# Two-layer masked graph transformer: attention over adjacency, then GELU feed-forward

A Trainium2 kernel in raw Bass, and a series of changes to it. Each change is traced through the code, then its result is given.

Each of two layers runs three phases separated by `phase_barrier`: normalisation with the QKV projection, attention, and output projection with feed-forward. In attention the tensor engine interleaves an A half, which scores a block of 512 queries so that the vector engine can find row maxima, with a B half, which recomputes the previous block's scores minus those maxima. The scalar engine exponentiates pairs of B scores into the four slots of `p_buf`, the pool engine masks some heads in place, and `gather_v` multiplies each quad of four heads by the values, accumulating in `ps_o`. The sync engine feeds `q_t`, `q_a`, `adj_in`, `xt` and `o_in` by DMA. Ordering rests on hand-counted semaphores, many of which start at a credit such as `ONE` or `CREDIT_PV`.

## The inputs

The reference program's inputs, by name, type and shape:

~~~text
x: float32 [4096, 128]
adj: int32 [4096, 4096]
L0_gnn_w_qkv: float32 [128, 384]
L0_gnn_w_proj: float32 [128, 128]
L0_gnn_b_proj: float32 [128]
L0_gnn_w1: float32 [128, 512]
L0_gnn_b1: float32 [512]
L0_gnn_w2: float32 [512, 128]
L0_gnn_b2: float32 [128]
L0_gnn_g1: float32 [128]
L0_gnn_be1: float32 [128]
L0_gnn_g2: float32 [128]
L0_gnn_be2: float32 [128]
L1_gnn_w_qkv: float32 [128, 384]
L1_gnn_w_proj: float32 [128, 128]
L1_gnn_b_proj: float32 [128]
L1_gnn_w1: float32 [128, 512]
L1_gnn_b1: float32 [512]
L1_gnn_w2: float32 [512, 128]
L1_gnn_b2: float32 [128]
L1_gnn_g1: float32 [128]
L1_gnn_be1: float32 [128]
L1_gnn_g2: float32 [128]
L1_gnn_be2: float32 [128]
~~~

## The kernel

This version passes the check below.

~~~python
from contextlib import ExitStack
import concourse.bass as bass
from concourse import mybir
ALU = mybir.AluOpType
ACT = mybir.ActivationFunctionType
F32 = mybir.dt.float32
BF16 = mybir.dt.bfloat16
I32 = mybir.dt.int32
P = 128
N = 4096
HEADS, HD = 8, 16
FF = 512
LAYERS = 2
EPS = 1e-5
SCALE = HD ** -0.5
TILE = 512
NB = N // TILE
NS = TILE // P
MT = N // P
MB = N // TILE
STEPS = MT // NS
CHUNK = 1024
NC = N // CHUNK
PARTS = 3
KROWS = 2 * PARTS * HD
MROWS = PARTS * HEADS
MASKED = -(2.0 ** 100)
LOWEST = -3e38
SPILLS = 2
P_SLOTS = 4
LAG = 2
POOL_OPS = ((0, 2), (2, 1), (4, 2))
POOL_HEADS = [h + i for h, n in POOL_OPS for i in range(n)]
Q_PAIRS = (1, 0, 2)
K_PAIRS = (1, 2, 0)
C_QKV, C_PROJ, C_W1, C_W2 = 0, 384, 512, 1024
C_BP, C_B2, C_G1 = 1536, 1664, 1792
C_BE1, C_G2, C_BE2, C_B1 = 1793, 1794, 1795, 1796
WCOLS = 1800
NAMES = ("w_qkv", "w_proj", "b_proj", "w1", "b1", "w2", "b2", "g1", "be1", "g2", "be2")
def gnn_kernel(nc, x, adj, weights, ident, ident_f, head_rows, out):
    ctx = ExitStack()
    with ctx:
        def sb(name, shape, dt):
            return ctx.enter_context(nc.sbuf_tensor(name, shape, dt))
        def sem(name):
            return ctx.enter_context(nc.semaphore(name))
        q_dram = nc.dram_tensor("q_parts_dram", (NB, KROWS, NS, HEADS, P), BF16, kind="Internal").ap()
        o_dram = nc.dram_tensor("attn_dram", (NB, P, 2, TILE), F32, kind="Internal").ap()
        w_dram = nc.dram_tensor("weights_dram", (LAYERS, P, WCOLS), F32, kind="Internal").ap()
        idb = sb("idb", [P, P], BF16)
        idf = sb("idf", [P, P], F32)
        zeros = sb("zeros", [P, 32], BF16)
        minus_half = sb("minus_half", [P, NS], F32)
        head_sel = sb("head_sel", [P, HEADS], F32)
        k_t = sb("k_t", [P, HEADS, N], BF16)
        v_sb = sb("v_sb", [P, MT, HEADS, HD], F32)
        q_t = sb("q_t", [P, 2, NS, HEADS, P], BF16)
        q_a = sb("q_a", [KROWS, 2, HEADS, P], BF16)
        adj_in = sb("adj_in", [P, 2, CHUNK], I32)
        mask_n = sb("mask_n", [P, 2, CHUNK], BF16)
        arena = sb("arena", [P, 2 * MT, TILE], BF16)
        mask_t = arena
        p_buf = sb("p_buf", [P, P_SLOTS, 4, TILE], F32)
        mask01 = sb("mask01", [P, 2, TILE], I32)
        spill = sb("spill", [P, SPILLS, TILE], BF16)
        v_cur = sb("v_cur", [P, 2, HEADS, 32], F32)
        rmax = sb("rmax", [P, HEADS], F32)
        rlast = sb("rlast", [P, HEADS], F32)
        neg = sb("neg", [P, (NS + 1) * HEADS], F32)
        neg_p = sb("neg_p", [P, NS, PARTS, HEADS], BF16)
        flat = arena[:].rearrange("p a b -> p (a b)")
        at = [0]
        def carve(cols, dt):
            width = 2 if dt == F32 else 1
            a = flat[:, at[0]:at[0] + cols * width]
            at[0] += cols * width
            return a.bitcast(F32) if dt == F32 else a
        wts = carve(WCOLS, F32)
        xt = carve(NS * P, F32).rearrange("p (t c) -> p t c", t=NS)
        xn = carve(NS * P, F32).rearrange("p (t c) -> p t c", t=NS)
        xn_t = carve(TILE, F32)
        stats = carve(NS * 6, F32).rearrange("p (t c) -> p t c", t=NS)
        mv = carve(NS * 2, F32).rearrange("p (t c) -> p t c", t=NS)
        ve = carve(NS, F32)
        rstd = carve(NS, F32)
        parts = carve(NS * 2 * HEADS * (PARTS + 1) * HD, BF16).rearrange("p (g a d) -> p g a d", a=PARTS + 1, d=HD)
        rest = carve(NS * 2 * HEADS * HD, F32).rearrange("p (g d) -> p g d", d=HD)
        q_out = carve(NS * HEADS * P, BF16).rearrange("p (t h c) -> p t h c", t=NS, h=HEADS)
        o_in = carve(2 * TILE, F32).rearrange("p (a c) -> p a c", a=2)
        rsum = carve(NS * HEADS, F32)
        attn = carve(NS * P, F32)
        attn_t = carve(TILE, F32)
        x2 = carve(NS * P, F32)
        x3 = carve(NS * P, F32)
        g_t = carve(4 * TILE, F32).rearrange("p (f c) -> p f c", f=4)
        o_sb = sb("o_sb", [P, 2, TILE], F32)
        PS = ctx.enter_context(nc.psum_tensor("PS", [P, 8, TILE], F32))
        ps_b, ps_o, ps_a = PS[:, 0:4, :], PS[:, 4:6, :], PS[:, 6:8, :]
        w_loaded, w_packed, w_here = sem("w_loaded"), sem("w_packed"), sem("w_here")
        x_copied = sem("x_copied")
        set_up = sem("set_up")
        phase_end = sem("phase_end")
        seen = sem("seen")
        x_loaded, var_ready, rstd_ready = sem("x_loaded"), sem("var_ready"), sem("rstd_ready")
        xn_ready, xn_turned, xn_kept = sem("xn_ready"), sem("xn_turned"), sem("xn_kept")
        qkv_ready, v_kept, parts_ready = sem("qkv_ready"), sem("v_kept"), sem("parts_ready")
        qk_turned, qk_kept_act, qk_kept_dve, q_stored = (
            sem("qk_turned"), sem("qk_kept_act"), sem("qk_kept_dve"), sem("q_stored"))
        qt_loaded, qa_loaded = sem("qt_loaded"), sem("qa_loaded")
        adj_loaded = [sem("adj_loaded_0"), sem("adj_loaded_1")]
        mask_made, mask_turned, mask_kept = sem("mask_made"), sem("mask_turned"), sem("mask_kept")
        a_scored, a_maxed = sem("a_scored"), sem("a_maxed")
        neg_set = sem("neg_set")
        neg_ready, neg_turned, neg_kept_act, neg_kept_dve = (
            sem("neg_ready"), sem("neg_turned"), sem("neg_kept_act"), sem("neg_kept_dve"))
        b_scored, b_exped, pv_done, v_set = sem("b_scored"), sem("b_exped"), sem("pv_done"), sem("v_set")
        mask01_made, p_masked = sem("mask01_made"), sem("p_masked")
        o_kept_act, o_kept_dve, o_stored = sem("o_kept_act"), sem("o_kept_dve"), sem("o_stored")
        o_loaded, o_turned, attn_ready = sem("o_loaded"), sem("o_turned"), sem("attn_ready")
        attn_turned, attn_kept, proj_ready = sem("attn_turned"), sem("attn_kept"), sem("proj_ready")
        hid_ready, gelu_done, ff_ready, x3_ready, out_stored = (
            sem("hid_ready"), sem("gelu_done"), sem("ff_ready"), sem("x3_ready"), sem("out_stored"))
        A_BLOCKS = MB * HEADS
        B_PAIRS = STEPS * 4
        B_QUADS = STEPS * 2
        CREDIT_SCORED, CREDIT_MAXED = 2 * A_BLOCKS, 3
        CREDIT_MASK = 2
        CREDIT_EXPED, CREDIT_PV, CREDIT_KEPT = 2, NS * B_QUADS + 1, 2
        B_MASKS = STEPS - 1
        B_POOLED = B_MASKS * len(POOL_OPS)
        ONE = 1
        from_one = {
            "sp": (q_stored, qt_loaded, qa_loaded, out_stored),
            "pool": (p_masked,),
            "pe": (qkv_ready, qk_turned, xn_turned, neg_turned, proj_ready, hid_ready, ff_ready, attn_turned),
            "act": (neg_kept_act, xn_kept, v_kept, qk_kept_act, o_kept_act, o_stored, gelu_done),
            "dve": (neg_kept_dve, neg_set, xn_ready, parts_ready, qk_kept_dve, o_kept_dve, attn_ready, x3_ready),
        }
        def phase_barrier(eng, L, n):
            eng.drain().then_inc(phase_end, 1)
            eng.wait_ge(phase_end, (L * 3 + (n + 1)) * 5)
            eng.sem_inc(seen, 1)
        ring = []
        for step in range(STEPS):
            ring += [("b", 4 * step), ("b", 4 * step + 1)]
            if step % 2 == 1:
                ring.append(("m", step // 2))
            ring += [("b", 4 * step + 2), ("b", 4 * step + 3)]
        assert len(ring) % 2 == 0
        slot_of = {use: i % 2 for i, use in enumerate(ring)}
        def slot_before(use, a, b):
            there = [u for u in ring if slot_of[u] == slot_of[use] and (b if u[0] == "b" else a)]
            i = there.index(use)
            return there[i - 1], i == 0
        def keep_turned(copy, g, i):
            bank = PS[0:KROWS, 6 + i % 2, :].bitcast(BF16)
            if i < 4:
                return copy(q_out[0:KROWS, :, 2 * i:2 * i + 2, :].rearrange("p t h c -> p h t c"),
                            bank.rearrange("p (h t c) -> p h t c", h=2, t=NS))
            return copy(k_t[0:KROWS, 2 * i - 8:2 * i - 6, bass.ds(g * TILE, TILE)],
                        bank.rearrange("p (h c) -> p h c", h=2))
        def keep_neg(copy, nb, i):
            src = ps_a[KROWS:KROWS + MROWS, i % 2, 0:TILE // 2].bitcast(BF16).rearrange("p (t a c) -> p t a c", t=NS, a=1)
            dst = q_t[KROWS:KROWS + MROWS, bass.ds(nb % 2, 1), :, 2 * i:2 * i + 2, :].rearrange("p a t h c -> p (a t) h c")
            return copy(dst, src.broadcast_to([MROWS, NS, 2, P]))
        block = ctx.enter_context(nc.Block())
        @block.sync
        def _(sp):
            for s in from_one["sp"]:
                sp.sem_inc(s, ONE)
            for l in range(LAYERS):
                w = weights[l]
                wd = w_dram[l]
                col = lambda a: a.rearrange("(p a) -> p a", a=1)
                row = lambda a: a.rearrange("(a p) -> a p", a=1).broadcast_to([P, P])
                sp.dma_start(wd[:, C_QKV:C_PROJ], w["w_qkv"]).then_inc(w_packed, 16)
                sp.dma_start(wd[:, C_PROJ:C_W1], w["w_proj"]).then_inc(w_packed, 16)
                sp.dma_start(wd[:, C_W1:C_W2], w["w1"]).then_inc(w_packed, 16)
                sp.dma_start(wd[:, C_W2:C_BP].rearrange("p (f c) -> p f c", f=4),
                             w["w2"].rearrange("(f p) c -> p f c", p=P)).then_inc(w_packed, 16)
                sp.dma_start(wd[:, C_BP:C_B2], row(w["b_proj"])).then_inc(w_packed, 16)
                sp.dma_start(wd[:, C_B2:C_G1], row(w["b2"])).then_inc(w_packed, 16)
                sp.dma_start(wd[:, C_G1:C_G1 + 1], col(w["g1"]), allow_slow_non_contiguous=True).then_inc(w_packed, 16)
                sp.dma_start(wd[:, C_BE1:C_BE1 + 1], col(w["be1"]), allow_slow_non_contiguous=True).then_inc(w_packed, 16)
                sp.dma_start(wd[:, C_G2:C_G2 + 1], col(w["g2"]), allow_slow_non_contiguous=True).then_inc(w_packed, 16)
                sp.dma_start(wd[:, C_BE2:C_BE2 + 1], col(w["be2"]), allow_slow_non_contiguous=True).then_inc(w_packed, 16)
                sp.dma_start(wd[:, C_B1:C_B1 + 4], w["b1"].rearrange("(f p) -> p f", p=P),
                             allow_slow_non_contiguous=True).then_inc(w_packed, 16)
            sp.dma_start(out.rearrange("(a b) c -> a (b c)", a=P), x.rearrange("(a b) c -> a (b c)", a=P)).then_inc(x_copied, 16)
            sp.wait_ge(w_packed, 16 * 11 * LAYERS)
            sp.wait_ge(x_copied, 16)
            def x_rows(g):
                return out[bass.ds(g * TILE, TILE), :].rearrange("(t p) c -> p t c", p=P)
            def load_adj(i, c):
                sp.dma_start(adj_in[:, c % 2, :], adj[bass.ds(i * P, P), c * CHUNK:(c + 1) * CHUNK]).then_inc(adj_loaded[c % 2], 16)
            load_adj(0, 0)
            with sp.Fori(0, LAYERS) as L:
                sp.dma_start(wts, w_dram[bass.ds(L, 1)].rearrange("a p c -> (a p) c")).then_inc(w_here, 16)
                with sp.Fori(0, NB) as g:
                    sp.wait_ge(xn_ready, (L * 2) * NB + g + ONE)
                    sp.dma_start(xt, x_rows(g)).then_inc(x_loaded, 16)
                    sp.wait_ge(qk_kept_act, (L * NB + g) * 4 + 2 + ONE)
                    sp.wait_ge(qk_kept_dve, (L * NB + g) * 4 + 2 + ONE)
                    sp.dma_start(q_dram[bass.ds(g, 1)].rearrange("a r t h c -> (a r) (t h c)"),
                                 q_out[0:KROWS].rearrange("p t h c -> p (t h c)")).then_inc(q_stored, 16)
                sp.wait_ge(q_stored, (L + 1) * NB * 16 + ONE)
                sp.sem_inc(seen, 1)
                phase_barrier(sp, L, 0)
                def load_sub_block(nb, q):
                    ia = (L * NB + nb) * NS + q
                    sp.wait_ge(a_scored, ia * A_BLOCKS + (CREDIT_SCORED - A_BLOCKS))
                    sp.sem_inc(seen, 1)
                    sp.wait_ge(qa_loaded, ia * 16 + ONE)
                    sp.dma_start(q_a[:, bass.ds(q % 2, 1)].rearrange("p a h c -> p (a h c)"),
                                 q_dram[bass.ds(nb, 1), :, bass.ds(q, 1)].rearrange("a r t h c -> (a r) (t h c)")).then_inc(qa_loaded, 16)
                    for c in range(1, NC):
                        sp.wait_ge(mask_made, ia * NC + (c - 1 + CREDIT_MASK))
                        load_adj(nb * NS + q, c)
                    sp.wait_ge(mask_made, ia * NC + (NC - 1 + CREDIT_MASK))
                    load_adj((nb * NS + q + 1) % (NB * NS), 0)
                with sp.Fori(0, NB) as nb:
                    with sp.Fori(0, 1) as q:
                        load_sub_block(nb, q)
                    sp.wait_ge(pv_done, (L * NB + nb) * (NS * B_QUADS) + ONE)
                    sp.sem_inc(seen, 1)
                    sp.wait_ge(qt_loaded, (L * NB + nb) * 16 + ONE)
                    sp.sem_inc(seen, 1)
                    sp.dma_start(q_t[0:KROWS, bass.ds(nb % 2, 1)].rearrange("p a t h c -> p (a t h c)"),
                                 q_dram[bass.ds(nb, 1)].rearrange("a r t h c -> (a r) (t h c)")).then_inc(qt_loaded, 16)
                    with sp.Fori(1, NS) as q:
                        load_sub_block(nb, q)
                phase_barrier(sp, L, 1)
                sp.dma_start(wts, w_dram[bass.ds(L, 1)].rearrange("a p c -> (a p) c")).then_inc(w_here, 16)
                with sp.Fori(0, NB) as g:
                    sp.wait_ge(xn_ready, (L * 2 + 1) * NB + g + ONE)
                    sp.dma_start(xt, x_rows(g)).then_inc(x_loaded, 16)
                    sp.dma_start(o_in, o_dram[bass.ds(g, 1)].rearrange("a p b c -> (a p) b c")).then_inc(o_loaded, 16)
                    sp.wait_ge(x3_ready, L * NB + g + 1 + ONE)
                    sp.dma_start(x_rows(g), x3.rearrange("p (t c) -> p t c", t=NS)).then_inc(out_stored, 16)
                sp.wait_ge(out_stored, (L + 1) * NB * 16 + ONE)
                sp.sem_inc(seen, 1)
                phase_barrier(sp, L, 2)
        @block.tensor
        def _(pe):
            for s in from_one["pe"]:
                pe.sem_inc(s, ONE)
            pe.sem_inc(a_scored, CREDIT_SCORED)
            pe.sem_inc(mask_turned, CREDIT_MASK)
            pe.sem_inc(pv_done, CREDIT_PV)
            pe.wait_ge(set_up, 5)
            def turn_normed(gx):
                pe.wait_ge(xn_ready, gx + 1 + ONE)
                pe.wait_ge(xn_kept, gx + ONE)
                for t in range(NS):
                    mm = pe.transpose(PS[:, 0, t * P:(t + 1) * P], xn[:, t, :], idf[:])
                mm.then_inc(xn_turned, 1)
            def project(L):
                with pe.Fori(0, NB) as g:
                    gi, gx = L * NB + g, L * 2 * NB + g
                    turn_normed(gx)
                    pe.wait_ge(xn_kept, gx + 1 + ONE)
                    pe.wait_ge(v_kept, gi + ONE)
                    pe.wait_ge(parts_ready, gi + ONE)
                    for t in range(NS):
                        mm = pe.matmul(PS[:, 1 + t, 0:384], xn_t[:, t * P:(t + 1) * P], wts[:, C_QKV:C_PROJ],
                                       start=True, stop=True)
                    mm.then_inc(qkv_ready, 1)
                    pe.wait_ge(parts_ready, gi + 1 + ONE)
                    for i in range(HEADS):
                        kept = qk_kept_dve if i % 2 else qk_kept_act
                        pe.wait_ge(kept, gi * 4 + i // 2 + ONE)
                        bank = PS[:, 6 + i % 2, :].bitcast(BF16)
                        for j in range(2):
                            hk = 2 * i + j
                            for r, first in enumerate(Q_PAIRS if hk < HEADS else K_PAIRS):
                                for t in range(NS):
                                    pair = parts[:, t * 2 * HEADS + hk, first:first + 2, :].rearrange("p a d -> p (a d)")
                                    mm = pe.transpose(bank[32 * r:32 * r + 32, (j * NS + t) * P:(j * NS + t + 1) * P],
                                                      pair, idb[:])
                        mm.then_inc(qk_turned, 1)
            def ring_slot(ia, ib, use, a, b):
                (kind, n), wrapped = slot_before(use, a, b)
                if kind == "b":
                    pe.wait_ge(b_exped, ib * B_PAIRS + (n + 1 - (B_PAIRS if wrapped else 0) + CREDIT_EXPED))
                else:
                    pe.wait_ge(mask_kept, ia * NC + (n + 1 - (NC if wrapped else 0) + CREDIT_KEPT))
                return 2 * slot_of[use]
            def score_a(ia, jb, nb, q, mb, h):
                k = mb * HEADS + h
                pe.wait_ge(a_maxed, ia * A_BLOCKS + (k - 1 + CREDIT_MAXED))
                if k < 2 and nb is not None:
                    pe.wait_ge(neg_kept_dve if k else neg_kept_act, jb * 2 + (2 + ONE))
                pe.matmul(ps_a[:, k % 2, :], q_a[:, bass.ds(q % 2, 1), h, :].rearrange("p a c -> p (a c)"),
                          k_t[0:KROWS, h, mb * TILE:(mb + 1) * TILE], start=True, stop=True).then_inc(a_scored, 1)
            def turn_mask(ia, ib, c, a, b):
                bank = ps_b[:, ring_slot(ia, ib, ("m", c), a, b), :].bitcast(BF16)
                pe.wait_ge(mask_made, ia * NC + (c + 1 + CREDIT_MASK))
                for i in range(CHUNK // P):
                    mm = pe.transpose(bank[:, i * P:(i + 1) * P], mask_n[:, c % 2, i * P:(i + 1) * P], idb[:])
                mm.then_inc(mask_turned, 1)
            def score_b(ia, ib, jb, nb, q, s, h, a):
                use = ("b", s * 4 + h // 2)
                if h % 2 == 0:
                    ring_slot(ia, ib, use, a, True)
                    if s == 0:
                        pe.wait_ge(neg_kept_dve if h % 4 else neg_kept_act, jb * 2 + (h // 4 + 1 + ONE))
                bank = ps_b[:, 2 * slot_of[use] + h % 2, :]
                masked = s < B_MASKS and h in POOL_HEADS
                mm = pe.matmul(bank, k_t[0:KROWS + MROWS, h, bass.ds(q * (STEPS * P) + s * P, P)],
                               q_t[0:KROWS + MROWS, bass.ds(nb % 2, 1), :, h, :], start=True, stop=masked)
                if not masked:
                    mm = pe.matmul(bank, idb[:], mask_t[:, bass.ds((nb % 2) * MT + q * STEPS + s, 1), :].rearrange("p a c -> p (a c)"),
                                   start=False, stop=True)
                if h % 2 == 1:
                    mm.then_inc(b_scored, 1)
            def gather_v(ib, t):
                s, quad = t // 2, t % 2
                pe.wait_ge(b_exped, ib * B_PAIRS + (2 * t + 2 + CREDIT_EXPED))
                if s < B_MASKS:
                    pe.wait_ge(p_masked, ib * B_POOLED + (len(POOL_OPS) * s + 2 + quad + ONE))
                if quad == 0:
                    pe.wait_ge(v_set, ib * STEPS + (s + 1))
                for j in range(4):
                    mm = pe.matmul(ps_o[32 * j:32 * j + 32, quad, :], v_cur[:, s % 2, 4 * quad + j, :],
                                   p_buf[:, t % P_SLOTS, j, :], start=False, stop=False, skip_group_check=True)
                mm.then_inc(pv_done, 1)
            def body(ia, ib, jb, nb, q, a, b):
                if a:
                    pe.wait_ge(qa_loaded, ia * 16 + 16 + ONE)
                for s in range(STEPS):
                    for quad in range(2):
                        if a and quad == 1 and s % 2 == 1:
                            turn_mask(ia, ib, s // 2, a, b)
                        t = 2 * s + quad
                        order = ["a0", "b0", "b1", "a1", "b2", "a2", "b3", "a3", "g0"]
                        if t == B_QUADS - 1:
                            order = ["a0", "b0", "b1", "a1", "b2", "b3", "g0", "a2", "g1", "a3", "g2"]
                        for kind, j in order:
                            if kind == "a" and a:
                                score_a(ia, jb, nb, q, s, 4 * quad + int(j))
                            if kind == "b" and b:
                                score_b(ia, ib, jb, nb, q, s, 4 * quad + int(j), a)
                            if kind == "g" and b and t >= LAG:
                                gather_v(ib, t - LAG + int(j))
            def turn_neg(ja):
                pe.wait_ge(neg_ready, ja + 1)
                for i in range(2):
                    bank = ps_a[:, i, :].bitcast(BF16)
                    for t in range(NS):
                        mm = pe.transpose(bank[KROWS:KROWS + MROWS, t * P:(t + 1) * P],
                                          neg_p[:, t, :, :].rearrange("p a h -> p (a h)"), idb[:])
                mm.then_inc(neg_turned, 1)
            def start_b(jb):
                pe.wait_ge(qt_loaded, jb * 16 + 16 + ONE)
                pe.wait_ge(mask_kept, jb * NS * NC + (NS * NC + CREDIT_KEPT))
                pe.wait_ge(o_kept_act, jb + ONE)
                pe.wait_ge(o_kept_dve, jb + ONE)
                for h in range(HEADS):
                    j = h % 4
                    pe.matmul(ps_o[32 * j:32 * j + 32, h // 4, :], zeros[:], k_t[:, 0, 0:TILE],
                              start=True, stop=False, skip_group_check=True)
            def attend(L):
                with pe.Fori(0, NS) as q:
                    body(L * NB * NS + q, None, None, None, q, True, False)
                turn_neg(L * NB)
                with pe.Fori(0, NB - 1) as nb:
                    start_b(L * NB + nb)
                    with pe.Fori(0, NS) as q:
                        ib = (L * NB + nb) * NS + q
                        body(ib + NS, ib, L * NB + nb, nb, q, True, True)
                    turn_neg(L * NB + nb + 1)
                start_b(L * NB + (NB - 1))
                with pe.Fori(0, NS) as q:
                    body(None, (L * NB + (NB - 1)) * NS + q, L * NB + (NB - 1), NB - 1, q, False, True)
            def feed_forward(L):
                with pe.Fori(0, NB) as g:
                    gi, gx = L * NB + g, (L * 2 + 1) * NB + g
                    pe.wait_ge(o_loaded, gi * 16 + 16)
                    pe.wait_ge(attn_ready, gi + ONE)
                    for t in range(NS):
                        for half in range(2):
                            i = 2 * t + half
                            mm = pe.transpose(PS[:, i // 4, (i % 4) * P:(i % 4 + 1) * P],
                                              o_in[:, half, t * P:(t + 1) * P], idf[:])
                    mm.then_inc(o_turned, 1)
                    pe.wait_ge(attn_ready, gi + 1 + ONE)
                    for t in range(NS):
                        mm = pe.transpose(PS[:, 2, t * P:(t + 1) * P], attn[:, t * P:(t + 1) * P], idf[:])
                    mm.then_inc(attn_turned, 1)
                    pe.wait_ge(attn_kept, gi + 1)
                    pe.wait_ge(x3_ready, gi + ONE)
                    for t in range(NS):
                        mm = pe.matmul(PS[:, 3, t * P:(t + 1) * P], attn_t[:, t * P:(t + 1) * P],
                                       wts[:, C_PROJ:C_W1], start=True, stop=True)
                    mm.then_inc(proj_ready, 1)
                    turn_normed(gx)
                    pe.wait_ge(xn_kept, gx + 1 + ONE)
                    pe.wait_ge(gelu_done, gi * 4 + ONE)
                    for f in range(4):
                        pe.matmul(PS[:, 4 + f, :], wts[:, C_W1 + f * P:C_W1 + (f + 1) * P], xn_t,
                                  start=True, stop=True).then_inc(hid_ready, 1)
                    pe.wait_ge(gelu_done, gi * 4 + 4 + ONE)
                    for t in range(NS):
                        for f in range(4):
                            mm = pe.matmul(PS[:, 3, t * P:(t + 1) * P], g_t[:, f, t * P:(t + 1) * P],
                                           wts[:, C_W2 + f * P:C_W2 + (f + 1) * P], start=f == 0, stop=f == 3)
                    mm.then_inc(ff_ready, 1)
            with pe.Fori(0, LAYERS) as L:
                pe.wait_ge(w_here, L * 32 + 16)
                pe.sem_inc(seen, 1)
                project(L)
                phase_barrier(pe, L, 0)
                attend(L)
                phase_barrier(pe, L, 1)
                pe.wait_ge(w_here, L * 32 + 32)
                pe.sem_inc(seen, 1)
                feed_forward(L)
                phase_barrier(pe, L, 2)
        @block.scalar
        def _(act):
            for s in from_one["act"]:
                act.sem_inc(s, ONE)
            act.sem_inc(b_exped, CREDIT_EXPED)
            act.sem_inc(mask_kept, CREDIT_KEPT)
            act.dma_start(idb[:], ident).then_inc(w_loaded, 16)
            act.dma_start(idf[:], ident_f).then_inc(w_loaded, 16)
            act.dma_start(head_sel[KROWS:P, :], head_rows).then_inc(w_loaded, 16)
            act.wait_ge(w_loaded, 48)
            act.drain().then_inc(set_up, 1)
            def keep_normed(gx, scale_col, bias_col):
                act.wait_ge(xn_turned, gx + 1 + ONE)
                nc.scalar.activation(xn_t, PS[:, 0, :], ACT.Identity, bias=wts[:, bias_col:bias_col + 1],
                                     scale=wts[:, scale_col:scale_col + 1]).then_inc(xn_kept, 1)
            def project(L):
                with act.Fori(0, NB) as g:
                    gi, gx = L * NB + g, L * 2 * NB + g
                    act.wait_ge(qkv_ready, gi + ONE)
                    keep_normed(gx, C_G1, C_BE1)
                    act.wait_ge(qkv_ready, gi + 1 + ONE)
                    nc.scalar.activation(v_sb[:, bass.ds(g * NS, NS)].rearrange("p t h d -> p t (h d)"),
                                         PS[:, 1:5, 256:384], ACT.Copy).then_inc(v_kept, 1)
                    act.wait_ge(q_stored, gi * 16 + ONE)
                    for i in range(0, HEADS, 2):
                        act.wait_ge(qk_turned, gi * 8 + (i + 1) + ONE)
                        keep_turned(nc.scalar.copy, g, i).then_inc(qk_kept_act, 1)
            def exp_pair(ib, pair):
                t, j = pair // 2, 2 * (pair % 2)
                slot = 2 * slot_of[("b", pair)]
                act.wait_ge(b_scored, ib * B_PAIRS + (pair + 1))
                if j == 0:
                    act.wait_ge(pv_done, ib * B_QUADS + (t - P_SLOTS + 1 + CREDIT_PV))
                nc.scalar.activation(p_buf[:, t % P_SLOTS, j:j + 2, :], ps_b[:, slot:slot + 2, :],
                                     ACT.Exp, scale=SCALE).then_inc(b_exped, 1)
            def keep_mask(ia, nb, q, c):
                act.wait_ge(mask_turned, ia * NC + (c + 1 + CREDIT_MASK))
                n = CHUNK // P
                nc.scalar.activation(mask_t[:, bass.ds((nb % 2) * MT + c * n, n), bass.ds(q * P, P)],
                                     ps_b[:, 2 * slot_of[("m", c)], :].bitcast(BF16).rearrange("p (m c) -> p m c", m=n),
                                     ACT.Copy).then_inc(mask_kept, 1)
            def make_mask01(ib, nb, q, s):
                act.wait_ge(p_masked, ib * B_POOLED + (len(POOL_OPS) * max(s - 1, 0) + ONE))
                nc.scalar.activation(mask01[:, s % 2, :],
                                     mask_t[:, bass.ds((nb % 2) * MT + q * STEPS + s, 1), :].rearrange("p a c -> p (a c)"),
                                     ACT.Copy, bias=1.0, scale=-1.0 / MASKED).then_inc(mask01_made, 1)
            def set_v(ib, q, s):
                act.wait_ge(pv_done, ib * B_QUADS + (2 * s - 2 + CREDIT_PV))
                nc.scalar.activation(v_cur[:, s % 2, :, 0:HD],
                                     v_sb[:, bass.ds(q * STEPS + s, 1), :, :].rearrange("p a h d -> p (a h) d"),
                                     ACT.Copy).then_inc(v_set, 1)
            def body(ia, ib, nba, nb, q, a, b):
                if b:
                    make_mask01(ib, nb, q, 0)
                for s in range(STEPS):
                    for k in range(4):
                        if a and s % 2 == 1 and k == 2:
                            keep_mask(ia, nba, q, s // 2)
                        if b:
                            exp_pair(ib, 4 * s + k)
                            if k == 0 and s + 1 < B_MASKS:
                                make_mask01(ib, nb, q, s + 1)
                            if k == 1:
                                set_v(ib, q, s)
            def keep_negs(ja, nb):
                act.wait_ge(neg_turned, ja + 1 + ONE)
                for i in (0, 2):
                    keep_neg(nc.scalar.copy, nb, i).then_inc(neg_kept_act, 1)
            def store_o(jb, nb):
                act.wait_ge(pv_done, jb * (NS * B_QUADS) + (NS * B_QUADS + CREDIT_PV))
                act.wait_ge(o_stored, jb * 16 + ONE)
                nc.scalar.copy(o_sb[:, 0, :], ps_o[:, 0, :]).then_inc(o_kept_act, 1)
                act.wait_ge(o_kept_act, jb + 1 + ONE)
                act.wait_ge(o_kept_dve, jb + 1 + ONE)
                act.dma_start(o_dram[bass.ds(nb, 1)].rearrange("a p b c -> (a p) (b c)"),
                              o_sb[:].rearrange("p b c -> p (b c)")).then_inc(o_stored, 16)
            def attend(L):
                with act.Fori(0, NS) as q:
                    body(L * NB * NS + q, None, 0, None, q, True, False)
                keep_negs(L * NB, 0)
                with act.Fori(0, NB - 1) as nb:
                    with act.Fori(0, NS) as q:
                        ib = (L * NB + nb) * NS + q
                        body(ib + NS, ib, nb + 1, nb, q, True, True)
                    store_o(L * NB + nb, nb)
                    keep_negs(L * NB + nb + 1, nb + 1)
                with act.Fori(0, NS) as q:
                    body(None, (L * NB + (NB - 1)) * NS + q, None, NB - 1, q, False, True)
                store_o(L * NB + (NB - 1), NB - 1)
                act.wait_ge(o_stored, (L + 1) * NB * 16 + ONE)
                act.sem_inc(seen, 1)
            def feed_forward(L):
                with act.Fori(0, NB) as g:
                    gi, gx = L * NB + g, (L * 2 + 1) * NB + g
                    act.wait_ge(attn_turned, gi + 1 + ONE)
                    act.wait_ge(proj_ready, gi + ONE)
                    nc.scalar.copy(attn_t, PS[:, 2, :]).then_inc(attn_kept, 1)
                    act.wait_ge(hid_ready, gi * 4 + ONE)
                    keep_normed(gx, C_G2, C_BE2)
                    act.wait_ge(ff_ready, gi + ONE)
                    for f in range(4):
                        act.wait_ge(hid_ready, gi * 4 + (f + 1) + ONE)
                        nc.scalar.activation(g_t[:, f, :], PS[:, 4 + f, :], ACT.Gelu_apprx_tanh,
                                             bias=wts[:, C_B1 + f:C_B1 + f + 1]).then_inc(gelu_done, 1)
            with act.Fori(0, LAYERS) as L:
                act.wait_ge(w_here, L * 32 + 16)
                project(L)
                phase_barrier(act, L, 0)
                attend(L)
                phase_barrier(act, L, 1)
                act.wait_ge(w_here, L * 32 + 32)
                feed_forward(L)
                phase_barrier(act, L, 2)
        @block.vector
        def _(dve):
            for s in from_one["dve"]:
                dve.sem_inc(s, ONE)
            dve.sem_inc(a_maxed, CREDIT_MAXED)
            dve.sem_inc(mask_made, CREDIT_MASK)
            def until(s, value):
                dve.wait_ge(s, value)
                dve.sem_inc(seen, 1)
            dve.memset(zeros[:], 0.0)
            dve.memset(minus_half[:], -0.5)
            dve.memset(v_cur[:], 0.0)
            dve.memset(rlast[:], 0.0)
            dve.drain()
            dve.memset(v_cur[:, :, :, HD:HD + 1], 1.0)
            dve.memset(k_t[KROWS:P, :, :], 1.0)
            dve.drain()
            dve.wait_ge(w_loaded, 48)
            for h in range(HEADS):
                dve.tensor_scalar(k_t[KROWS:P, h, :], k_t[KROWS:P, h, :], head_sel[KROWS:P, h:h + 1], None, ALU.mult)
            dve.drain().then_inc(set_up, 4)
            def norm(src, gx):
                for t in range(NS):
                    dve.bn_stats(stats[:, t, :], src[:, t, :])
                dve.drain()
                for t in range(NS):
                    last = dve.bn_aggr(mv[:, t, :], stats[:, t, :])
                last.then_inc(var_ready, 1)
                until(rstd_ready, gx + 1)
                until(xn_turned, gx + ONE)
                for t in range(NS):
                    last = dve.tensor_scalar(xn[:, t, :], src[:, t, :], mv[:, t, 0:1], rstd[:, t:t + 1],
                                             ALU.subtract, ALU.mult)
                last.then_inc(xn_ready, 1)
            def project(L):
                with dve.Fori(0, NB) as g:
                    gi, gx = L * NB + g, L * 2 * NB + g
                    until(x_loaded, gx * 16 + 16)
                    norm(xt, gx)
                    until(v_kept, gi + 1 + ONE)
                    until(qk_turned, gi * 8 + ONE)
                    qk = PS[:, 1:5, 0:256].rearrange("p t (g d) -> p t g d", d=HD)
                    p4 = parts.rearrange("p (t g) a d -> p t g a d", t=NS)
                    r4 = rest.rearrange("p (t g) d -> p t g d", t=NS)
                    dve.tensor_copy(p4[:, :, :, 0, :], qk)
                    dve.drain()
                    dve.tensor_tensor(r4, qk, p4[:, :, :, 0, :], ALU.subtract)
                    dve.tensor_copy(parts[:, :, 1, :], parts[:, :, 0, :])
                    dve.drain()
                    dve.tensor_copy(parts[:, :, 2, :], rest)
                    dve.drain()
                    dve.tensor_tensor(parts[:, :, 3, :], rest, parts[:, :, 2, :], ALU.subtract).then_inc(parts_ready, 1)
                    until(q_stored, gi * 16 + ONE)
                    for i in range(1, HEADS, 2):
                        until(qk_turned, gi * 8 + (i + 1) + ONE)
                        keep_turned(dve.tensor_copy, g, i).then_inc(qk_kept_dve, 1)
            def make_mask(ia, c, first=False):
                until(adj_loaded[c % 2], ia * (NC // 2 * 16) + (c // 2 + 1) * 16)
                until(mask_turned, ia * NC + (c - 1 + CREDIT_MASK))
                if not first:
                    until(a_maxed, ia * A_BLOCKS + (2 * HEADS * (c - 1) + CREDIT_MAXED))
                dve.tensor_scalar(mask_n[:, c % 2, :], adj_in[:, c % 2, :], 0.0, MASKED,
                                  ALU.is_equal, ALU.mult).then_inc(mask_made, 1)
            def keep_max(ia, q):
                until(a_maxed, ia * A_BLOCKS + CREDIT_MAXED)
                dve.tensor_scalar(neg[:, bass.ds(q * HEADS, HEADS)], rlast[:], -1.0, None, ALU.mult).then_inc(neg_set, 1)
            def body(ia, q, jn):
                for mb in range(MB):
                    c = mb // 2
                    if mb % 2 == 0:
                        until(mask_made, ia * NC + (c + 1 + CREDIT_MASK))
                    for h in range(HEADS):
                        k = mb * HEADS + h
                        if mb == 0 and h == 4:
                            keep_max(ia, q)
                        if mb % 2 == 1 and h == 4:
                            make_mask(ia + (c + 1) // NC, (c + 1) % NC)
                        if mb == MB - 1 and h == 0:
                            until(neg_set, jn + (1 + ONE))
                        until(a_maxed, ia * A_BLOCKS + (k + 1 - SPILLS + CREDIT_MAXED))
                        until(a_scored, ia * A_BLOCKS + (k + 1 + CREDIT_SCORED))
                        first = LOWEST if mb == 0 else rmax[:, h:h + 1]
                        into = rlast if mb == MB - 1 else rmax
                        dve.tensor_tensor_reduce(spill[:, k % SPILLS, :], ps_a[:, k % 2, :],
                                                 mask_n[:, c % 2, (mb % 2) * TILE:(mb % 2 + 1) * TILE],
                                                 1.0, first, ALU.add, ALU.max, into[:, h:h + 1]).then_inc(a_maxed, 1)
            def sub_blocks(ja, nb):
                with dve.Fori(0, NS) as q:
                    body(ja * NS + q, q, ja * (NS + 1) + q)
                keep_max((ja + 1) * NS, NS)
                until(neg_set, ja * (NS + 1) + (NS + 1 + ONE))
                split_neg(ja, nb)
            def split_neg(ja, nb):
                n3 = neg[:, HEADS:].rearrange("p (t h) -> p t h", t=NS)
                until(neg_turned, ja + ONE)
                dve.tensor_copy(neg_p[:, :, 0, :], n3)
                dve.drain()
                dve.tensor_tensor(n3, n3, neg_p[:, :, 0, :], ALU.subtract)
                dve.drain()
                dve.tensor_copy(neg_p[:, :, 1, :], n3)
                dve.drain()
                dve.tensor_tensor(neg_p[:, :, 2, :], n3, neg_p[:, :, 1, :], ALU.subtract).then_inc(neg_ready, 1)
            def keep_negs(ja, nb):
                until(neg_turned, ja + 1 + ONE)
                for i in (1, 3):
                    keep_neg(dve.tensor_copy, nb, i).then_inc(neg_kept_dve, 1)
            def keep_o(jb):
                until(pv_done, jb * (NS * B_QUADS) + (NS * B_QUADS + CREDIT_PV))
                until(o_stored, jb * 16 + ONE)
                dve.tensor_copy(o_sb[:, 1, :], ps_o[:, 1, :]).then_inc(o_kept_dve, 1)
            def attend(L):
                sub_blocks(L * NB, 0)
                keep_negs(L * NB, 0)
                with dve.Fori(0, NB - 1) as nb:
                    sub_blocks(L * NB + nb + 1, nb + 1)
                    keep_o(L * NB + nb)
                    keep_negs(L * NB + nb + 1, nb + 1)
                keep_o(L * NB + (NB - 1))
            def feed_forward(L):
                with dve.Fori(0, NB) as g:
                    gi, gx = L * NB + g, (L * 2 + 1) * NB + g
                    until(o_turned, gi + 1)
                    rows = PS[:, 0:2, :].rearrange("p b (g d) -> p (b g) d", d=32)
                    sums = rsum.rearrange("p (g d) -> p g d", d=1)
                    dve.reciprocal(sums, rows[:, :, HD:HD + 1])
                    dve.drain()
                    until(attn_turned, gi + ONE)
                    dve.tensor_tensor(attn.rearrange("p (g d) -> p g d", d=HD), rows[:, :, 0:HD],
                                      sums.broadcast_to([P, NS * HEADS, HD]), ALU.mult).then_inc(attn_ready, 1)
                    until(x_loaded, gx * 16 + 16)
                    bp = wts[:, C_BP:C_B2].rearrange("p (a c) -> p a c", a=1).broadcast_to([P, NS, P])
                    b2 = wts[:, C_B2:C_G1].rearrange("p (a c) -> p a c", a=1).broadcast_to([P, NS, P])
                    x2v = x2.rearrange("p (t c) -> p t c", t=NS)
                    dve.tensor_tensor(x2v, xt, bp, ALU.add)
                    dve.drain()
                    until(proj_ready, gi + 1 + ONE)
                    dve.tensor_tensor(x2, PS[:, 3, :], x2, ALU.add)
                    dve.drain()
                    norm(x2v, gx)
                    dve.drain()
                    dve.tensor_tensor(x2v, x2v, b2, ALU.add)
                    dve.drain()
                    until(ff_ready, gi + 1 + ONE)
                    until(out_stored, gi * 16 + ONE)
                    dve.tensor_tensor(x3, PS[:, 3, :], x2, ALU.add).then_inc(x3_ready, 1)
            make_mask(0, 0, first=True)
            with dve.Fori(0, LAYERS) as L:
                until(w_here, L * 32 + 16)
                project(L)
                phase_barrier(dve, L, 0)
                attend(L)
                phase_barrier(dve, L, 1)
                until(w_here, L * 32 + 32)
                feed_forward(L)
                phase_barrier(dve, L, 2)
        @block.gpsimd
        def _(pool):
            for s in from_one["pool"]:
                pool.sem_inc(s, ONE)
            pool.wait_ge(set_up, 5)
            def rstds(gx0):
                with pool.Fori(0, NB) as g:
                    pool.wait_ge(var_ready, gx0 + g + 1)
                    pool.sem_inc(seen, 1)
                    pool.tensor_scalar(ve, mv[:, :, 1], EPS, None, ALU.add)
                    pool.drain()
                    pool.tensor_tensor(rstd, ve, minus_half[:], ALU.pow).then_inc(rstd_ready, 1)
            def masks(L):
                with pool.Fori(0, NB) as nb:
                    with pool.Fori(0, NS) as q:
                        ib = (L * NB + nb) * NS + q
                        for s in range(B_MASKS):
                            for i, (h, n) in enumerate(POOL_OPS):
                                t, j = 2 * s + h // 4, h % 4
                                if i == 0:
                                    pool.wait_ge(mask01_made, ib * B_MASKS + (s + 1))
                                    pool.sem_inc(seen, 1)
                                pool.wait_ge(b_exped, ib * B_PAIRS + (4 * s + h // 2 + 1 + CREDIT_EXPED))
                                p = p_buf[:, t % P_SLOTS, j:j + n, :].bitcast(I32)
                                pool.tensor_tensor(p, p, mask01[:, s % 2, :].rearrange("p (a c) -> p a c", a=1).broadcast_to([P, n, TILE]),
                                                   ALU.mult).then_inc(p_masked, 1)
            with pool.Fori(0, LAYERS) as L:
                rstds(L * 2 * NB)
                phase_barrier(pool, L, 0)
                masks(L)
                phase_barrier(pool, L, 1)
                rstds((L * 2 + 1) * NB)
                phase_barrier(pool, L, 2)
def kernel(**inputs):
    import numpy as np
    import ml_dtypes
    import concourse.bacc as bacc
    from concourse.bass_utils import run_bass_kernel_spmd
    nc = bacc.Bacc("TRN2", target_bir_lowering=False, num_devices=1, dynamic_dma_scratch_size=1024)
    arrays, aps = {}, {}
    def give(name, a):
        a = np.ascontiguousarray(a)
        arrays[f"in_{name}"] = a
        aps[name] = nc.dram_tensor(f"in_{name}", a.shape, mybir.dt.from_np(a.dtype), kind="ExternalInput").ap()
        return aps[name]
    give("x", inputs["x"])
    give("adj", inputs["adj"])
    weights = [{n: give(f"L{l}_gnn_{n}", inputs[f"L{l}_gnn_{n}"]) for n in NAMES} for l in range(LAYERS)]
    ident = give("ident", np.eye(P, dtype=ml_dtypes.bfloat16))
    ident_f = give("ident_f", np.eye(P, dtype=np.float32))
    rows = np.zeros((P - KROWS, HEADS), np.float32)
    for i in range(MROWS):
        rows[i, i % HEADS] = 1.0
    head_rows = give("head_rows", rows)
    out = nc.dram_tensor("out_dram", (N, P), F32, kind="ExternalOutput").ap()
    gnn_kernel(nc, aps["x"], aps["adj"], weights, ident, ident_f, head_rows, out)
    r = run_bass_kernel_spmd(nc, [arrays], core_ids=[0])
    return r.results[0]["out_dram"]
~~~

## The check

Each version is built for the chip and then run in the instruction-level simulator with its race detector on. The run must end, and the outputs must be finite and agree with the reference within bounds. A version can fail by a data race (a PSUM bank conflict among them), a semaphore race, a deadlock, NaN or inf, wrong values, a read of memory that it has not written, or a refusal by the build. The simulator fills memory that was never written with NaN and refuses most reads of bytes that still belong to an earlier tile.

## Change 1, to the kernel above

~~~diff
--- before.py
+++ after.py
@@ -207,29 +207,25 @@
                 sp.wait_ge(q_stored, (L + 1) * NB * 16 + ONE)
                 sp.sem_inc(seen, 1)
                 phase_barrier(sp, L, 0)
-                def load_sub_block(nb, q):
-                    ia = (L * NB + nb) * NS + q
-                    sp.wait_ge(a_scored, ia * A_BLOCKS + (CREDIT_SCORED - A_BLOCKS))
-                    sp.sem_inc(seen, 1)
-                    sp.wait_ge(qa_loaded, ia * 16 + ONE)
-                    sp.dma_start(q_a[:, bass.ds(q % 2, 1)].rearrange("p a h c -> p (a h c)"),
-                                 q_dram[bass.ds(nb, 1), :, bass.ds(q, 1)].rearrange("a r t h c -> (a r) (t h c)")).then_inc(qa_loaded, 16)
-                    for c in range(1, NC):
-                        sp.wait_ge(mask_made, ia * NC + (c - 1 + CREDIT_MASK))
-                        load_adj(nb * NS + q, c)
-                    sp.wait_ge(mask_made, ia * NC + (NC - 1 + CREDIT_MASK))
-                    load_adj((nb * NS + q + 1) % (NB * NS), 0)
                 with sp.Fori(0, NB) as nb:
-                    with sp.Fori(0, 1) as q:
-                        load_sub_block(nb, q)
                     sp.wait_ge(pv_done, (L * NB + nb) * (NS * B_QUADS) + ONE)
                     sp.sem_inc(seen, 1)
                     sp.wait_ge(qt_loaded, (L * NB + nb) * 16 + ONE)
                     sp.sem_inc(seen, 1)
                     sp.dma_start(q_t[0:KROWS, bass.ds(nb % 2, 1)].rearrange("p a t h c -> p (a t h c)"),
                                  q_dram[bass.ds(nb, 1)].rearrange("a r t h c -> (a r) (t h c)")).then_inc(qt_loaded, 16)
-                    with sp.Fori(1, NS) as q:
-                        load_sub_block(nb, q)
+                    with sp.Fori(0, NS) as q:
+                        ia = (L * NB + nb) * NS + q
+                        sp.wait_ge(a_scored, ia * A_BLOCKS + (CREDIT_SCORED - A_BLOCKS))
+                        sp.sem_inc(seen, 1)
+                        sp.wait_ge(qa_loaded, ia * 16 + ONE)
+                        sp.dma_start(q_a[:, bass.ds(q % 2, 1)].rearrange("p a h c -> p (a h c)"),
+                                     q_dram[bass.ds(nb, 1), :, bass.ds(q, 1)].rearrange("a r t h c -> (a r) (t h c)")).then_inc(qa_loaded, 16)
+                        for c in range(1, NC):
+                            sp.wait_ge(mask_made, ia * NC + (c - 1 + CREDIT_MASK))
+                            load_adj(nb * NS + q, c)
+                        sp.wait_ge(mask_made, ia * NC + (NC - 1 + CREDIT_MASK))
+                        load_adj((nb * NS + q + 1) % (NB * NS), 0)
                 phase_barrier(sp, L, 1)
                 sp.dma_start(wts, w_dram[bass.ds(L, 1)].rearrange("a p c -> (a p) c")).then_inc(w_here, 16)
                 with sp.Fori(0, NB) as g:
@@ -332,17 +328,17 @@
                     for quad in range(2):
                         if a and quad == 1 and s % 2 == 1:
                             turn_mask(ia, ib, s // 2, a, b)
-                        t = 2 * s + quad
-                        order = ["a0", "b0", "b1", "a1", "b2", "a2", "b3", "a3", "g0"]
-                        if t == B_QUADS - 1:
-                            order = ["a0", "b0", "b1", "a1", "b2", "b3", "g0", "a2", "g1", "a3", "g2"]
-                        for kind, j in order:
+                        for kind, j in ("a0", "b0", "b1", "a1", "b2", "a2", "b3", "a3"):
                             if kind == "a" and a:
                                 score_a(ia, jb, nb, q, s, 4 * quad + int(j))
                             if kind == "b" and b:
                                 score_b(ia, ib, jb, nb, q, s, 4 * quad + int(j), a)
-                            if kind == "g" and b and t >= LAG:
-                                gather_v(ib, t - LAG + int(j))
+                        t = 2 * s + quad
+                        if b and t >= LAG:
+                            gather_v(ib, t - LAG)
+                if b:
+                    for t in range(B_QUADS - LAG, B_QUADS):
+                        gather_v(ib, t)
             def turn_neg(ja):
                 pe.wait_ge(neg_ready, ja + 1)
                 for i in range(2):
~~~

The change moves the `q_t` load ahead of every `q_a` and `adj` load of a sync trip, and issues each `gather_v` after a quad's scores, with the last `LAG` after the step loop. Two things are to be checked: whether the `pv_done` value awaited before the `q_t` load is reached without that block's `q_a`, and whether the later gathers still come in time for `exp_pair` and `set_v`.

`pv_done` starts at `CREDIT_PV`, 65, and every `gather_v` adds 1, 64 per block. The `q_t` load of block j waits for 64j + 1. Blocks 0 and 1 need 1 and 65, present from the start. Block 2 needs 129, all of block 0's gathers. These run in the trip whose A half is block 1, and that block's `q_a` and `adj` loads, with chunk 0 of block 2, belong to earlier sync trips. The wait therefore never needs `q_a` of its own block. The awaited gathers follow the scores that read this half of `q_t`; the Trainium skill's TensorE page states that MATMULs complete in program order, so the half is free.

`exp_pair` of quad t waits for ib·16 + t + 62, which means gathers 0 to t − 4. Gather t − 4 follows quad t − 2's scores, ahead of quad t's. `set_v(s)` needs gathers through 2s − 3, issued after quad 2s − 1. Gathers 14 and 15 wait for exponentials that need only gathers 0 to 11, and both precede the next sub-block's scores. Every wait is met.

Verdict: it passes the check.

Result: the version passed the check.

## Change 2, to the kernel above

~~~diff
--- before.py
+++ after.py
@@ -341,8 +341,12 @@
                                 score_a(ia, jb, nb, q, s, 4 * quad + int(j))
                             if kind == "b" and b:
                                 score_b(ia, ib, jb, nb, q, s, 4 * quad + int(j), a)
-                            if kind == "g" and b and t >= LAG:
-                                gather_v(ib, t - LAG + int(j))
+                        t = 2 * s + quad
+                        if b and t >= LAG:
+                            gather_v(ib, t - LAG)
+                if b:
+                    for t in range(B_QUADS - LAG, B_QUADS):
+                        gather_v(ib, t)
             def turn_neg(ja):
                 pe.wait_ge(neg_ready, ja + 1)
                 for i in range(2):
~~~

The change takes `gather_v` out of the `order` loop, calling it once after each quad from `LAG` on and for the last `LAG` quads after the step loop. Two things are to be checked: whether each quad of a sub-block is gathered exactly once now that the "g" entries match no branch, and whether `exp_pair` and `set_v` can proceed on the `pv_done` counts available before the final gathers.

The loop over `order` now tests only `kind == "a"` and `kind == "b"`, so "g0", "g1" and "g2" pass without effect. Both lists still carry a0 to a3 and b0 to b3 once each. After the loop, t = 2 to 15 calls `gather_v(ib, t - LAG)` for quads 0 to 13, and `range(B_QUADS - LAG, B_QUADS)` adds 14 and 15. That makes 16 gathers per sub-block and 64 per block, the number `store_o` and `keep_o` wait for beyond `CREDIT_PV`.

`pv_done` starts at 65. `exp_pair` of quad t waits for ib·16 + t + 62, so quad 15 needs 12 gathers of its sub-block; gathers 0 to 12 are issued before quad 15's scores. `set_v(7)` waits for ib·16 + 77, again 12. Neither needs a gather that is now issued late.

Gathers 13, 14 and 15 wait for pairs up to 31, for `p_masked` through step 6 and for `v_set` of step 7, none of which waits for them. They write banks 4 and 5, while scores use 0 to 3 and 6 to 7, so a2 and a3 may run ahead of them.

Verdict: it passes the check.

Result: the version passed the check.

## Change 3, to the kernel above

~~~diff
--- before.py
+++ after.py
@@ -232,12 +232,21 @@
                         load_sub_block(nb, q)
                 phase_barrier(sp, L, 1)
                 sp.dma_start(wts, w_dram[bass.ds(L, 1)].rearrange("a p c -> (a p) c")).then_inc(w_here, 16)
-                with sp.Fori(0, NB) as g:
+                def load_group(g):
+                    sp.wait_ge(o_turned, L * NB + g + ONE)
+                    sp.dma_start(o_in, o_dram[bass.ds(g, 1)].rearrange("a p b c -> (a p) b c")).then_inc(o_loaded, 16)
                     sp.wait_ge(xn_ready, (L * 2 + 1) * NB + g + ONE)
                     sp.dma_start(xt, x_rows(g)).then_inc(x_loaded, 16)
-                    sp.dma_start(o_in, o_dram[bass.ds(g, 1)].rearrange("a p b c -> (a p) b c")).then_inc(o_loaded, 16)
+                def store_group(g):
                     sp.wait_ge(x3_ready, L * NB + g + 1 + ONE)
                     sp.dma_start(x_rows(g), x3.rearrange("p (t c) -> p t c", t=NS)).then_inc(out_stored, 16)
+                with sp.Fori(0, 2) as g:
+                    load_group(g)
+                with sp.Fori(0, NB - 2) as g:
+                    load_group(g + 2)
+                    store_group(g)
+                with sp.Fori(NB - 2, NB) as g:
+                    store_group(g)
                 sp.wait_ge(out_stored, (L + 1) * NB * 16 + ONE)
                 sp.sem_inc(seen, 1)
                 phase_barrier(sp, L, 2)
~~~

The change splits the feed-forward transfers into `load_group` and `store_group`, runs loads two groups ahead of stores, and makes each `o_in` load wait on `o_turned`. Two things are to be checked: whether `xt` is free for group `g + 2` once its `xn_ready` wait passes, before group `g` is stored, and whether `o_turned`, from its starting value, can reach `L * NB + g + ONE` before group `g` is loaded.

`xt` is read once per feed-forward group, in `dve.tensor_tensor(x2v, xt, bp, ALU.add)`, followed by a drain and then `norm`, whose last instruction increments `xn_ready`. `load_group(g + 2)` waits for (L·2 + 1)·8 + g + 3; with a start of 1 that means group g + 1 has been normalised and `xt` is free. That norm needs `x3` of group g, which needs only stores up to g − 1, issued in earlier trips. The store of group g reads `x3`, not `xt`. This place holds.

`o_turned` appears in no `from_one` list, so it starts at 0. With L = 0, `load_group(0)` waits for 0·8 + 0 + 1 = 1 before it issues the `o_in` load. The only increment is the tensor engine's `mm.then_inc(o_turned, 1)`, behind `pe.wait_ge(o_loaded, gi * 16 + 16)`, which needs 16. `o_loaded` is 0, and the DMA that adds 16 is the one the sync engine holds back.

Each waits for the other. The vector engine stands at `until(o_turned, gi + 1)`, the scalar engine at `attn_turned` and the pool engine at `var_ready`. The first feed-forward group deadlocks.

Verdict: it deadlocks.

Result: the version deadlocked.

~~~text
DeadlockException: Deadlock detected!
simulate(): machine quiescent with 5 timeline(s) still parked — deadlock:
  Core 0: PE waits for SP, SP waits for PE.
  The program has branches, so an instruction said to be still to come may never run.
  Core 0: PE is stuck at I-3284 (RegisterAlu, just before kernel.py:393): o_loaded (Sem143) is 0 and must be >= 16. SP I-367 (DMACopy, kernel.py:237) would add 16, but comes 1 instruction after I-6447, where SP is stuck; 1 more instruction would add to it.
  Core 0: SP is stuck at I-6447 (FusedRegOps, just before kernel.py:237): o_turned (Sem144) is 0 and must be >= 1. PE I-3293 (Matmult, kernel.py:393) would add 1, but comes 8 instructions after I-3284, where PE is stuck.
[cut]
~~~
